# A change to a kernel

A Trainium2 kernel in raw Bass. Each change is traced through the code before it is run; then its result is given, and at the end why.

## The inputs

From the reference program:

~~~python
kernel_name = 'mk_perceiver_d1_seqx_r4_7c4dc3'
~~~

The reference program's inputs, by name, type and shape:

~~~text
x: float32 [1, 128, 256]
ctx_1024: float32 [1, 12544, 256]
L0_xattn_Wq: float32 [256, 256]
L0_xattn_bq: float32 [256]
L0_xattn_Wk: float32 [256, 256]
L0_xattn_bk: float32 [256]
L0_xattn_Wv: float32 [256, 256]
L0_xattn_bv: float32 [256]
L0_attn_w_ln1: float32 [256]
L0_attn_w_ln2: float32 [256]
L0_attn_W_qkvz: float32 [256, 3072]
L0_attn_W_ba: float32 [256, 16]
L0_attn_conv_w: float32 [2048, 4]
L0_attn_dt_bias: float32 [8]
L0_attn_A_log: float32 [8]
L0_attn_gate_norm_w: float32 [128]
L0_attn_W_out: float32 [1024, 256]
L0_attn_W_router: float32 [256, 8]
L0_attn_W_gate_e: float32 [8, 256, 128]
L0_attn_W_up_e: float32 [8, 256, 128]
L0_attn_W_down_e: float32 [8, 128, 256]
L0_ffn_rw1: float32 [256, 1024]
L0_ffn_rb1: float32 [1024]
L0_ffn_rw2: float32 [1024, 8]
L0_ffn_rb2: float32 [8]
L0_ffn_W1: float32 [8, 256, 1024]
L0_ffn_b1: float32 [8, 1024]
L0_ffn_W2: float32 [8, 1024, 256]
L0_ffn_b2: float32 [8, 256]
~~~

## The kernel

This version passes the check below. Parts that the changes do not touch are left out, as marked.

~~~python
from contextlib import ExitStack
import concourse.bass as bass
from concourse import mybir
P = 128
T = 128
D = 256
DC = D // P
S = 12544
GT = 7
NG = S // P // GT
RING = 4
GK = GT * P
HALF = GK // 2
NC = DC * GT
HK, HV = 4, 8
KEY, VAL = HK * P, HV * P
CONV = 2 * KEY + VAL
NCH = CONV // P
E = 8
FF = 1024
FC = FF // P
SLOTS = 4
LEVELS = 7
CHANNELS = (1, 0, 2, 3)
V_LEVEL = 3
CTX_BANKS = (0, 1, 7, 0)
LN_EPS, RMS_EPS = 1e-5, 1e-6
NORM = 1.0 / 16.0
# ... lines 29 to 31 left out
ALU = mybir.AluOpType
ACT = mybir.ActivationFunctionType
AX = mybir.AxisListType.X
def columns(sizes):
    at, out = 0, {}
    for name, n in sizes:
        out[name] = (at, at + n)
        at += n
    return out, at
EARLY, EARLY_N = columns([
# ... lines 42 to 47 left out
EARLY_CUTS = (0, EARLY["wq"][0], EARLY["wv"][0], EARLY_N)
LATE, LATE_USED = columns([
    ("qkvz", DC * (CONV + VAL)), ("ba", DC * 2 * HV), ("out", HV * D), ("gate", DC * E * P),
    ("up", DC * E * P), ("down", E * D), ("router", DC * E), ("rw1", DC * FF), ("rw2", FC * E)])
EXPERT_N = DC * FF + FC * D
LATE_PARTS = NG - RING
EARLY_SLOTS = 2
PART_N = -(-(LATE_USED + EARLY_SLOTS * EXPERT_N) // LATE_PARTS)
LATE_N = PART_N * LATE_PARTS
assert NG * GK == S
def perceiver(nc, early, late, experts, ctx, bv, b2, out):
    with ExitStack() as stack:
        def sb(name, cols, dt=F32, rows=P):
            return stack.enter_context(nc.sbuf_tensor(name, [rows, cols], dt))
        def sem(name):
            return stack.enter_context(nc.semaphore(name))
        E_sb = sb("early_sb", EARLY_N)
        W_sb = sb("late_sb", LATE_N)
        R1 = sb("ring", RING * GT * D)
        def parts(overlay, name, cols):
            return [overlay.enter_context(nc.sbuf_tensor(f"{name}_{part}", [P, cols], F32R)) for part in ("hi", "lo")]
        with ExitStack() as overlay:
            ctxN = parts(overlay, "ctx", 2 * GT * D)
        late_slots = sb("late_slots", (SLOTS - EARLY_SLOTS) * EXPERT_N)
        with ExitStack() as overlay:
            ctxT = parts(overlay, "ctxT", NC * P)
            G = parts(overlay, "G", D)
            PT = parts(overlay, "probsT", GK)
        R2 = sb("work", 8192)
        bv_sb = R2[0:1, 7296:7552]
        sixteenth = R2[0:1, 7552:7552 + P]
        gateT = R2[0:E, 2048:2048 + P]
        b2_sb = sb("b2_sb", D, rows=E)
        psum = stack.enter_context(nc.psum_tensor("psum", [P, 8, 512], F32))
        bank = [psum[:, i, :] for i in range(8)]
        def early_at(name):
            a, b = EARLY[name]
            return E_sb[:, a:b]
        def late_at(name, **kw):
            a, b = LATE[name]
            return W_sb[:, a:b].rearrange("p (c n) -> p c n", **kw)
        x = early_at("x")
        ident = early_at("ident")
        tri = early_at("tri")
        strict = early_at("strict")
        negmask = early_at("negmask")
        m0 = early_at("m0")
# ... lines 95 to 109 left out
        slots = [W_sb[:, LATE_USED + j * EXPERT_N:LATE_USED + (j + 1) * EXPERT_N] for j in range(EARLY_SLOTS)]
# ... lines 111 to 116 left out
        AW = R1[:, 0:2048].rearrange("p (h a t) -> p h a t", h=HV, a=2)
        DT = R1[:, 2048:3072].rearrange("p (h t) -> p h t", h=HV)
        gstrict = R1[:, 3072:4096].rearrange("p (h t) -> p h t", h=HV)
        X = R1[:, 4096:5120].rearrange("p (h t) -> p h t", h=HV)
        Y = R1[:, 5120:6144].rearrange("p (h t) -> p h t", h=HV)
        Bv = R1[:, 6144:7168].rearrange("p (h t) -> p h t", h=HV)
        qkvT = R2[:, 0:2048].rearrange("p (c t) -> p c t", c=NCH)
        squares = R2[:, 2048:3072].rearrange("p (c t) -> p c t", c=2 * HK)
        zs = R2[:, 3072:4096].rearrange("p (h t) -> p h t", h=HV)
        steps = [R2[:, 4096 + 1024 * i:5120 + 1024 * i].rearrange("p (h t) -> p h t", h=HV) for i in range(2)]
        delta = R2[:, 6144:7168].rearrange("p (h t) -> p h t", h=HV)
        core = R2[:, 7168:8192].rearrange("p (h t) -> p h t", h=HV)
        rawv = core
        tap = gstrict
        coreT = R1[:, 2048:3072].rearrange("p (h t) -> p h t", h=HV)
        gact = R1[:, 0:1024].rearrange("p (e i) -> p e i", e=E)
        prod = R1[:, 1024:2048].rearrange("p (e i) -> p e i", e=E)
        prodT = R1[:, 3072:4096].rearrange("p (e i) -> p e i", e=E)
        relT = R2[:, 0:1024].rearrange("p (c t) -> p c t", c=FC)
        hT = [R2[:, 4096 + 1024 * i:5120 + 1024 * i].rearrange("p (c t) -> p c t", c=FC) for i in range(2)]
        xn = sb("xn", D)
        xT = sb("xT", D)
        QT = R2[:, 6784:7040]
        OT = R2[:, 7040:7296]
        scratch = R2[:, 7680:7936]
        hh = sb("hh", D)
        O = sb("O", D)
        xb = sb("xb", D)
        x1 = sb("x1", D)
        h0, xh = x, xb
        smalls, SMALL_N = columns([
            ("stats", 6), ("mv", 2), ("sd", 2), ("rs", 2), ("qb", 1), ("M", 2), ("mx", 1), ("nb", 1), ("dm", 2),
            ("al", 2), ("rowsum", 2), ("l", 1), ("rl", 1), ("w1p", DC), ("w2p", DC), ("negA", HV), ("beta", HV),
            ("u", HV), ("au", HV), ("sp", HV), ("g", HV), ("ba", 2 * HV), ("n2", 2 * HK), ("kap", HV), ("ki", HK), ("kn", HK), ("eq", HK),
            ("ms", HV), ("f", HV), ("lg", E), ("top", 8), ("w", 2), ("th", 1), ("idf", 8), ("e1", E), ("e2", E),
            ("route", E), ("gate", E), ("eps", 4), ("dummy", 8), ("spare", 2)])
        sm = sb("smalls", SMALL_N)
        topi = sb("topi", 8, U32)
        def s_(name, a=0, b=None):
            lo, hi = smalls[name]
            return sm[:, lo + a:(hi if b is None else lo + b)]
        names = """early_in early3_in rows_in late_in out_done
            consts_set eps_set
            early2_in dve_chain act_chain pool_chain conv_v steps_zeroed y_free credit mx_done dm_done l_done exp_tab m_done y_ident cleared
            ln_var ln_sd ln_xn ln_T ln_xT q_ready q_done g_ready g_done qb_done bv_ready
            ctx_transposed ctxT_hi ctxT_lo ctx_hi ctx_lo probsT_hi scores_ready max_ready exp_done alpha_done probs_transposed probsT_lo pv_done acc_done
            o_T o_copied att_ready
            var1_done sd1_done xz_done xz_T xz_copied ba_done ba_read softplus_in u_ready eau_done ln1p_done g_done2 gs_done
            proj_bank tap0_done conv_done silu_done z_done zs_done
            beta_done sq_done n2_done n2_read kn_in kn_done decay_done dt_done gram_done aw_done vT_done bv_done
            y_init x_T x_init x_done t_mm t_done y_step y_done delta_mm delta_done o_mm osq_done ms_done f_sd f_done core_done core_done2 zo_done raw_v core_T coreT_done
            out_mm h_done hsq_done hsd_done x2_done x2_T x2_copied lg_mm th_in th_done route_done gu_mm gact_done prod_done prod_T prodT_done
            moe_mm x3_done ln3_sd xf_done xf_T xf_copied r1_mm rel_done rel_done2 sc_mm sc_in sc_th gate_done gate_T gateT_done b2_mm acc_init
            h_mm hT_done hT2_done y_mm y_added h0_done""".split()
        s = {n: sem(n) for n in names}
        ctx_in = [sem(f"ctx_in{r}") for r in range(RING)]
        slot_in = [sem(f"slot_in{r}") for r in range(SLOTS)]
        def half(t, c):
            return t[:, c * P:(c + 1) * P]
        block = stack.enter_context(nc.Block())
        @block.sync
        def _(sp):
            def early_part(i, done):
                at = slice(EARLY_CUTS[i], EARLY_CUTS[i + 1])
                sp.dma_start(E_sb[:, at], early[:, at]).then_inc(s[done], 16)
            early_part(0, "early_in")
            early_part(1, "early2_in")
            sp.dma_start(bv_sb[:, :], bv).then_inc(s["rows_in"], 16)
            sp.dma_start(b2_sb[:, :], b2).then_inc(s["rows_in"], 16)
            ctx_g = ctx.rearrange("(p g t) d -> p g (t d)", p=P, g=NG)
            R1g = R1[:, :].rearrange("p (r n) -> p r n", r=RING)
            def group(g, r):
                sp.dma_start(R1g[:, r, :], ctx_g[:, g, :]).then_inc(ctx_in[r], 16)
            def part(i):
                sp.dma_start(W_sb[:, bass.ts(i, PART_N)], late[i, :, :]).then_inc(s["late_in"], 16)
            group(0, 0)
            early_part(2, "early3_in")
            for r in range(1, RING):
                group(r, r)
            with sp.Fori(0, 2) as i:
                for r in range(RING):
                    part(i * RING + r)
                    sp.wait_ge(s["ctx_lo"], i * RING + (r + 1))
                    group(i * RING + (RING + r), r)
            for r in range(2):
                part(2 * RING + r)
                sp.wait_ge(s["ctx_lo"], 2 * RING + r + 1)
                group(3 * RING + r, r)
            sp.wait_ge(s["pv_done"], NG)
            for j in range(EARLY_SLOTS, SLOTS):
                sp.dma_start(slots[j], experts[j - EARLY_SLOTS, :, :]).then_inc(slot_in[j], 16)
            for j in range(SLOTS):
                sp.wait_ge(s["y_mm"], j + 3)
                sp.dma_start(slots[j], experts[SLOTS - EARLY_SLOTS + j, :, :]).then_inc(slot_in[j], 16)
            sp.wait_ge(s["m_done"], 1)
            sp.dma_start(out, O[:, :]).then_inc(s["out_done"], 16)
            sp.wait_ge(s["out_done"], 16)
        @block.gpsimd
        def _(pool):
            nc.gpsimd.memset(s_("eps", 0, 1), LN_EPS).then_inc(s["eps_set"], 1)
            nc.gpsimd.memset(s_("eps", 1, 2), LN_EPS * RMS_EPS).then_inc(s["eps_set"], 1)
            nc.gpsimd.memset(s_("eps", 2, 3), RMS_EPS).then_inc(s["eps_set"], 1)
            nc.gpsimd.memset(s_("eps", 3, 4), 1.0).then_inc(s["eps_set"], 1)
            nc.gpsimd.memset(sixteenth[:, :], NORM).then_inc(s["consts_set"], 1)
            nc.gpsimd.memset(O[:, :], 0.0).then_inc(s["consts_set"], 1)
            nc.gpsimd.memset(s_("l"), 0.0).then_inc(s["consts_set"], 1)
            nc.gpsimd.memset(s_("M", 0, 1), -3e38).then_inc(s["consts_set"], 1)
            def ctx_lo_parts(g, r):
                pool.wait_ge(s["ctx_hi"], g + 1)
                nc.gpsimd.tensor_tensor(ctxNv[1][:, r % 2], ring[:, r], ctxNv[0][:, r % 2], ALU.subtract).then_inc(s["ctx_lo"], 1)
            with pool.Fori(0, 3) as i:
                for j in range(RING):
                    ctx_lo_parts(i * RING + j, j)
            for g in range(3 * RING, NG):
                ctx_lo_parts(g, g % RING)
            pool.wait_ge(s["pv_done"], NG)
            pool.wait_ge(s["early_in"], 16)
            nc.gpsimd.tensor_copy(Y, ident.rearrange("p (a t) -> p a t", a=1).to_broadcast([P, HV, P])).then_inc(s["y_ident"], 1)
            for i in range(2):
                nc.gpsimd.memset(steps[i], 0.0).then_inc(s["steps_zeroed"], 1)
            for b in range(2):
                pool.wait_ge(s["raw_v"], b + 1)
                chunks = slice(2 * HK + 4 * b, 2 * HK + 4 * b + 4)
                for d in range(4):
                    w = conv_w[:, chunks, 3 - d:4 - d].to_broadcast([P, 4, T - d])
                    product = qkvT[:, chunks, :] if d == 0 else tap[:, 4 * b:4 * b + 4, d:T]
                    nc.gpsimd.tensor_tensor(product, rawv[:, 4 * b:4 * b + 4, 0:T - d], w, ALU.mult).then_inc(s["pool_chain"], 1)
                    pool.wait_ge(s["pool_chain"], 6 * b + max(1, 2 * d))
                    if d > 0:
                        nc.gpsimd.tensor_tensor(qkvT[:, chunks, d:T], qkvT[:, chunks, d:T], product, ALU.add)\
                            .then_inc(s["conv_v" if d == 3 else "pool_chain"], 1)
                        pool.wait_ge(s["conv_v"] if d == 3 else s["pool_chain"], b + 1 if d == 3 else 6 * b + 2 * d + 1)
            for lv in range(3, LEVELS):
                pool.wait_ge(s["y_step"], 2 * (lv - 2))
                nc.gpsimd.memset(steps[lv % 2], 0.0).then_inc(s["steps_zeroed"], 1)
        @block.tensor
        def _(pe):
            def transposes(pairs, done):
                for o, i in pairs:
                    last = nc.tensor.transpose(o, i, ident)
                last.then_inc(done, 1)
            def wide(o, lhs, rhs, n=DC):
                for c in range(n):
                    last = nc.tensor.matmul(o, lhs(c), rhs(c), start=(c == 0), stop=(c == n - 1))
                return last
            def ctx_transposes(g, r, quads):
                for q in quads:
                    if q == 3:
                        pe.wait_ge(s["ctxT_lo"], g * 4 + 1)
                    blocks = range(4 * q, min(4 * q + 4, NC))
                    transposes([(bank[CTX_BANKS[q]][:, (b % 4) * P:(b % 4 + 1) * P],
                                 ring[:, r, b % GT, (b // GT) * P:(b // GT + 1) * P]) for b in blocks],
                               s["ctx_transposed"])
# ... lines 270 to 274 left out
            pe.wait_ge(s["consts_set"], 4)
            nc.tensor.matmul(bank[3][:, 0:D], sixteenth[:, :], bv_sb[:, :], start=True, stop=True).then_inc(s["bv_ready"], 1)
            pe.wait_ge(s["ln_xT"], 1)
            for m in range(DC):
# ... lines 279 to 285 left out
            a = EARLY["bk"][0]
            wide(bank[6][:, D:D + 1], lambda c: half(QT, c), lambda c: E_sb[:, a + c:a + c + 1]).then_inc(s["g_ready"], 1)
            def scores(g, first=False):
                if not first:
                    pe.wait_ge(s["exp_done"], g)
                for hf in range(2):
                    pe.wait_ge(s["ctxT_lo"], g * 4 + (3 + hf))
                    terms = [(a, b, c) for a, b in ((0, 0), (1, 0), (0, 1)) for c in range(DC)]
                    for i, (a, b, c) in enumerate(terms):
                        last = nc.tensor.matmul(bank[2 + hf][:, 0:HALF], G[a][:, c * P:(c + 1) * P],
                                                ctxTv[b][:, c, hf * HALF:(hf + 1) * HALF], start=(i == 0), stop=(i == len(terms) - 1))
                last.then_inc(s["scores_ready"], 1)
            def probs_transposes(g, first=False):
                pe.wait_ge(s["exp_done"], g + 1)
                if not first:
                    pe.wait_ge(s["probsT_lo"], g * 2)
                for q, tiles in ((0, range(0, 4)), (1, range(4, 7))):
                    transposes([(bank[4 + q][:, (t % 4) * P:(t % 4 + 1) * P], probs[:, t * P:(t + 1) * P]) for t in tiles],
                               s["probs_transposed"])
# ... lines 305 to 323 left out
            with pe.Fori(0, 3) as i:
                for j in range(RING):
                    g = i * RING + (j + 1)
                    scores(g)
                    r = (j + 2) % RING
                    pe.wait_ge(ctx_in[r], i * 16 + (32 if j >= 2 else 16))
                    ctx_transposes(i * RING + (j + 2), r, range(3))
                    attend(i * RING + j, j)
# ... lines 332 to 346 left out
            def project(i):
                for k in range(4):
                    n = 4 * CHANNELS[i] + k
                    last = wide(bank[1 + i][:, k * P:(k + 1) * P], lambda c: w_qkvz[:, c, n * P:(n + 1) * P], lambda c: half(xT, c))
                last.then_inc(s["proj_bank"], 1)
            def project_z(b):
                wide(bank[5 + b][:, :], lambda c: half(xT, c),
                     lambda c: w_qkvz[:, c, CONV + 512 * b:CONV + 512 * (b + 1)]).then_inc(s["z_done"], 1)
# ... lines 355 to 369 left out
            def lengths(first):
                for c in range(first, first + HK):
                    last = nc.tensor.matmul(bank[0][:, c:c + 1], squares[:, c, :], ones[:, 0:1], start=True, stop=True)
                last.then_inc(s["n2_done"], 1)
            def gram(k, other):
                o = bank[1 + k // 2][:, (k % 2) * 256 + other * P:(k % 2) * 256 + (other + 1) * P]
                return nc.tensor.matmul(o, qkvT[:, HK + k, :], qkvT[:, HK + k if other == 0 else k, :], start=True, stop=True)
# ... lines 377 to 451 left out
            pe.wait_ge(s["x2_copied"], 1)
            wide(bank[1][:, D:D + E], lambda c: half(xT, c), lambda c: w_router[:, c, :]).then_inc(s["lg_mm"], 1)
            def gate_up(b, o, w):
                wide(bank[o + b][:, :], lambda c: half(xT, c), lambda c: w[:, c, 512 * b:512 * (b + 1)]).then_inc(s["gu_mm"], 1)
            def products(b):
                pe.wait_ge(s["prod_done"], 4 * b + 4)
                transposes([(bank[3 + b][:, k * P:(k + 1) * P], prod[:, 4 * b + k, :]) for k in range(4)], s["prod_T"])
            def downs(b):
                pe.wait_ge(s["prodT_done"], b + 1)
                for e in range(4 * b, 4 * b + 4):
                    last = nc.tensor.matmul(bank[0][:, 0:D], prodT[:, e, :], w_down[:, e, :], start=(e == 0), stop=(e == E - 1))
                return last
# ... lines 464 to 470 left out
            last = downs(1)
            last.then_inc(s["moe_mm"], 1)
            pe.wait_ge(s["xf_done"], 1)
            transposes([(half(bank[1], c), half(xn, c)) for c in range(DC)], s["xf_T"])
            pe.wait_ge(s["xf_copied"], 1)
            for n in range(FC):
                last = wide(half(bank[3 + n // 2], n % 2), lambda c: rw1[:, c, n * P:(n + 1) * P], lambda c: half(xT, c))
                if n % 2:
                    last.then_inc(s["r1_mm"], 1)
            for n in range(FC):
                if n % 4 == 0:
                    pe.wait_ge(s["rel_done"], n // 4 + 1)
                if n % 4 == 2:
                    pe.wait_ge(s["rel_done2"], n // 4 + 1)
                last = nc.tensor.matmul(bank[0][:, D:D + E], relT[:, n, :], rw2[:, n, :], start=(n == 0), stop=(n == FC - 1))
            last.then_inc(s["sc_mm"], 1)
            with pe.Fori(0, E // SLOTS) as i:
                for j in range(SLOTS):
                    w1 = slots[j][:, 0:DC * FF].rearrange("p (c n) -> p c n", c=DC)
                    w2 = slots[j][:, DC * FF:EXPERT_N].rearrange("p (c n) -> p c n", c=FC)
                    pe.wait_ge(slot_in[j], i * 16 + (1 if j < EARLY_SLOTS else 16))
                    for b in range(2):
                        for k in range(4):
                            n = 4 * b + k
                            last = wide(bank[3 + 2 * (j % 2) + b][:, k * P:(k + 1) * P], lambda c: w1[:, c, n * P:(n + 1) * P], lambda c: half(xT, c))
                        last.then_inc(s["h_mm"], 1)
                    pe.wait_ge(s["y_free"], i * SLOTS + (j + 1))
                    for n in range(FC):
                        if n == 0:
                            pe.wait_ge(s["hT_done"], i * SLOTS + (j + 1))
                        if n == FC // 2:
                            pe.wait_ge(s["hT2_done"], i * SLOTS + (j + 1))
                        last = nc.tensor.matmul(bank[1 + j % 2][:, 0:D], hT[j % 2][:, n, :], w2[:, n, :], start=(n == 0), stop=(n == FC - 1))
                    last.then_inc(s["y_mm"], 1)
            pe.wait_ge(s["gate_done"], 1)
            nc.tensor.transpose(bank[7][0:E, 0:P], s_("gate"), ident).then_inc(s["gate_T"], 1)
            pe.wait_ge(s["gateT_done"], 1)
            nc.tensor.matmul(bank[0][:, 0:D], gateT[:, :], b2_sb[:, :], start=True, stop=True).then_inc(s["b2_mm"], 1)
        @block.scalar
        def _(act):
            chain = [0]
            def link(ins):
                chain[0] += 1
                ins.then_inc(s["act_chain"], 1)
                act.wait_ge(s["act_chain"], chain[0])
            act.wait_ge(s["eps_set"], 4)
            nc.scalar.activation(s_("spare", 0, 1), s_("eps", 3, 4), ACT.Sqrt).then_inc(s["act_chain"], 1)
            chain[0] += 1
            act.wait_ge(s["early_in"], 16)
# ... lines 520 to 524 left out
            for m in range(DC):
                nc.scalar.activation(QT[:, m * P:(m + 1) * P], bank[5][:, m * P:(m + 1) * P], ACT.Identity,
                                     bias=E_sb[:, a + m:a + m + 1]).then_inc(s["q_done"], 1)
            def hi_parts(g, quads, first=False):
                if not first:
                    act.wait_ge(s["scores_ready"], g)
                for q in quads:
                    act.wait_ge(s["ctx_transposed"], g * 4 + (q + 1))
                    n = min(512, NC * P - 512 * q)
                    nc.scalar.activation(ctxT[0][:, 512 * q:512 * q + n], bank[CTX_BANKS[q]][:, 0:n], ACT.Copy).then_inc(s["ctxT_hi"], 1)
            def exps(g, b, first=False):
                act.wait_ge(s["max_ready"], g + 1)
                if not first:
                    act.wait_ge(s["probs_transposed"], g * 2)
                    act.wait_ge(s["acc_done"], g)
                nc.scalar.activation(probs[:, :].rearrange("p (z k) -> p z k", z=2), psum[:, 2:4, 0:HALF], ACT.Exp,
                                     bias=s_("nb"), accum_out=s_("rowsum", b, b + 1)).then_inc(s["exp_done"], 1)
                nc.scalar.activation(s_("al", b, b + 1), s_("dm", b, b + 1), ACT.Exp).then_inc(s["alpha_done"], 1)
            def ctx_hi_parts(g, r, first=False):
                if not first:
                    act.wait_ge(s["pv_done"], g - 1)
                nc.scalar.activation(ctxNv[0][:, r % 2], ring[:, r], ACT.Copy).then_inc(s["ctx_hi"], 1)
            def probs_hi_parts(g, first=False):
                if not first:
                    act.wait_ge(s["pv_done"], g)
                for q, tiles in ((0, 4), (1, 3)):
                    act.wait_ge(s["probs_transposed"], g * 2 + (q + 1))
                    nc.scalar.activation(probsT[0][:, 4 * q:4 * q + tiles, :], bank[4 + q][:, 0:tiles * P].rearrange("p (t q) -> p t q", q=T),
                                         ACT.Copy).then_inc(s["probsT_hi"], 1)
            hi_parts(0, range(4), first=True)
            hi_parts(1, range(3))
# ... lines 556 to 570 left out
            act.wait_ge(s["o_T"], 1)
            nc.scalar.activation(OT[:, :], bank[0][:, 0:D], ACT.Copy).then_inc(s["o_copied"], 1)
            act.wait_ge(s["var1_done"], 1)
            nc.scalar.activation(s_("sd", 0, 1), s_("mv", 1, 2), ACT.Sqrt, bias=s_("eps", 0, 1)).then_inc(s["sd1_done"], 1)
# ... lines 575 to 590 left out
            for i in range(2):
                act.wait_ge(s["conv_done"], i + 1)
                at = slice(4 * CHANNELS[i], 4 * CHANNELS[i] + 4)
                nc.scalar.activation(qkvT[:, at, :], qkvT[:, at, :], ACT.Silu).then_inc(s["silu_done"], 1)
                act.wait_ge(s["silu_done"], i + 1)
                nc.scalar.activation(squares[:, at, :], qkvT[:, at, :], ACT.Square).then_inc(s["sq_done"], 1)
                if i == 0:
                    nc.scalar.activation(s_("beta"), s_("ba", 0, HV), ACT.Tanh, scale=0.5).then_inc(s["beta_done"], 1)
                act.wait_ge(s["proj_bank"], 3 + i)
                nc.scalar.activation(rawv[:, 4 * i:4 * i + 4, :], bank[3 + i][:, :].rearrange("p (h t) -> p h t", h=4), ACT.Copy).then_inc(s["raw_v"], 1)
            for b in range(2):
                act.wait_ge(s["x_T"], b + 1)
                nc.scalar.activation(X[:, 4 * b:4 * b + 4, :], bank[3 + b][:, :].rearrange("p (h t) -> p h t", h=4), ACT.Copy).then_inc(s["x_init"], 1)
            for b in range(2):
                act.wait_ge(s["z_done"], b + 1)
                nc.scalar.activation(zs[:, 4 * b:4 * b + 4, :], bank[5 + b][:, :].rearrange("p (h t) -> p h t", h=4), ACT.Silu).then_inc(s["zs_done"], 1)
            for b in range(2):
                act.wait_ge(s["conv_v"], b + 1)
                at = slice(2 * HK + 4 * b, 2 * HK + 4 * b + 4)
                nc.scalar.activation(qkvT[:, at, :], qkvT[:, at, :], ACT.Silu).then_inc(s["silu_done"], 1)
            act.wait_ge(s["kn_in"], 1)
            link(nc.scalar.activation(s_("kn"), s_("n2", HK, 2 * HK), ACT.Sqrt, bias=s_("eps", 2, 3)))
# ... lines 613 to 618 left out
            for b in range(2):
                act.wait_ge(s["delta_mm"], b + 1)
                nc.scalar.activation(delta[:, 4 * b:4 * b + 4, :], bank[3 + b][:, :].rearrange("p (h t) -> p h t", h=4), ACT.Copy).then_inc(s["delta_done"], 1)
            act.wait_ge(s["o_mm"], 1)
            nc.scalar.activation(squares[:, 0:4, :], bank[5][:, :].rearrange("p (h t) -> p h t", h=4), ACT.Square).then_inc(s["osq_done"], 1)
# ... lines 624 to 648 left out
                                     scale=s_("rs", 0, 1)).then_inc(s["gact_done"], 1)
            for b in range(2):
                act.wait_ge(s["prod_T"], b + 1)
                nc.scalar.activation(prodT[:, 4 * b:4 * b + 4, :], bank[3 + b][:, :].rearrange("p (h t) -> p h t", h=4), ACT.Copy).then_inc(s["prodT_done"], 1)
            act.wait_ge(s["x3_done"], 1)
            nc.scalar.activation(s_("sd", 0, 1), s_("mv", 1, 2), ACT.Sqrt, bias=s_("eps", 0, 1)).then_inc(s["ln3_sd"], 1)
            a = EARLY["rb1"][0]
            for i in (1, 3):
                act.wait_ge(s["r1_mm"], i + 1)
                for n in (2 * i, 2 * i + 1):
                    last = nc.scalar.activation(relT[:, n, :], half(bank[3 + i], n % 2), ACT.Relu, bias=E_sb[:, a + n:a + n + 1])
                last.then_inc(s["rel_done2"], 1)
            act.wait_ge(s["sc_in"], 1)
            nc.scalar.activation(s_("th"), s_("dm", 0, 1), ACT.Tanh, scale=0.5).then_inc(s["sc_th"], 1)
            a = EARLY["b1"][0]
            with act.Fori(0, E // SLOTS) as i:
                for j in range(SLOTS):
                    act.wait_ge(s["h_mm"], i * 8 + (2 * j + 1))
                    act.wait_ge(s["y_mm"], i * SLOTS + (j + 1))
                    for k in range(4):
                        last = nc.scalar.activation(hT[j % 2][:, k, :], bank[3 + 2 * (j % 2)][:, k * P:(k + 1) * P], ACT.Relu,
                                                    bias=E_sb[:, bass.ds(i * (SLOTS * FC) + (a + j * FC + k), 1)])
                    last.then_inc(s["hT_done"], 1)
            act.wait_ge(s["gate_T"], 1)
            nc.scalar.activation(gateT[:, :], bank[7][0:E, 0:P], ACT.Copy).then_inc(s["gateT_done"], 1)
        @block.vector
        def _(dve):
            V = nc.vector
            chain = [0]
            def link(ins):
                chain[0] += 1
                ins.then_inc(s["dve_chain"], 1)
                dve.wait_ge(s["dve_chain"], chain[0])
            def moments(t):
                link(V.bn_stats(s_("stats"), t))
                return V.bn_aggr(s_("mv"), s_("stats"))
            def lo_parts(g, quads):
                for q in quads:
                    dve.wait_ge(s["ctxT_hi"], g * 4 + (q + 1))
                    n = min(512, NC * P - 512 * q)
                    at = slice(512 * q, 512 * q + n)
                    V.tensor_tensor(ctxT[1][:, at], bank[CTX_BANKS[q]][:, 0:n], ctxT[0][:, at], ALU.subtract).then_inc(s["ctxT_lo"], 1)
            V.memset(s_("dummy", 0, 1), 0.0).then_inc(s["y_free"], 2)
            V.memset(s_("dummy", 1, 2), 0.0).then_inc(s["y_mm"], 2)
            V.memset(s_("dummy", 2, 3), 0.0).then_inc(s["acc_done"], 1)
            for j in range(EARLY_SLOTS):
                V.memset(s_("dummy", 3 + j, 4 + j), 0.0).then_inc(slot_in[j], 1)
            dve.wait_ge(s["early_in"], 16)
            moments(x).then_inc(s["ln_var"], 1)
            dve.wait_ge(s["ln_sd"], 1)
            link(V.reciprocal(s_("rs", 0, 1), s_("sd", 0, 1)))
            V.tensor_scalar(xn[:, :], x, s_("mv", 0, 1), s_("rs", 0, 1), ALU.subtract, ALU.mult).then_inc(s["ln_xn"], 1)
            V.tensor_scalar(s_("w1p"), early_at("w_ln1"), 1.0, None, ALU.add).then_inc(s["dve_chain"], 1)
            V.tensor_scalar(s_("w2p"), early_at("w_ln2"), 1.0, None, ALU.add).then_inc(s["dve_chain"], 1)
            chain[0] += 2
            dve.wait_ge(s["ln_T"], 1)
            V.tensor_copy(xT[:, :], bank[4][:, 0:D]).then_inc(s["ln_xT"], 1)
            dve.wait_ge(s["bv_ready"], 1)
            V.tensor_tensor(xb[:, :], bank[3][:, 0:D], x, ALU.add).then_inc(s["g_done"], 1)
            lo_parts(0, range(2))
            dve.wait_ge(s["g_ready"], 1)
            V.tensor_copy(s_("qb"), bank[6][:, D:D + 1]).then_inc(s["g_done"], 1)
            link(V.tensor_copy(G[0][:, :], bank[6][:, 0:D]))
            V.tensor_tensor(G[1][:, :], bank[6][:, 0:D], G[0][:, :], ALU.subtract).then_inc(s["g_done"], 1)
            dve.wait_ge(s["g_done"], 3)
            dve.wait_ge(s["consts_set"], 4)
            def maxima(g, b):
                dve.wait_ge(s["scores_ready"], g + 1)
                V.tensor_reduce(s_("mx"), psum[:, 2:4, 0:HALF], mybir.AxisListType.XY, ALU.max).then_inc(s["mx_done"], 1)
                dve.wait_ge(s["mx_done"], g * 2 + 1)
                V.tensor_scalar(s_("M", 1 - b, 2 - b), s_("mx"), s_("qb"), s_("M", b, b + 1), ALU.add, ALU.max).then_inc(s["mx_done"], 1)
                dve.wait_ge(s["mx_done"], g * 2 + 2)
                V.tensor_tensor(s_("dm", b, b + 1), s_("M", b, b + 1), s_("M", 1 - b, 2 - b), ALU.subtract).then_inc(s["dm_done"], 1)
                V.tensor_tensor(s_("nb"), s_("qb"), s_("M", 1 - b, 2 - b), ALU.subtract).then_inc(s["max_ready"], 1)
            def accumulate(g, b):
                dve.wait_ge(s["pv_done"], g + 1)
                dve.wait_ge(s["acc_done"], g + 1)
                V.scalar_tensor_tensor(O[:, :], O[:, :], s_("al", b, b + 1), bank[6][:, 0:D], ALU.mult, ALU.add).then_inc(s["acc_done"], 1)
            def sums(g, b):
                dve.wait_ge(s["exp_done"], g + 1)
                dve.wait_ge(s["alpha_done"], g + 1)
                dve.wait_ge(s["l_done"], g)
                V.scalar_tensor_tensor(s_("l"), s_("l"), s_("al", b, b + 1), s_("rowsum", b, b + 1), ALU.mult, ALU.add).then_inc(s["l_done"], 1)
            def probs_lo_parts(g):
                for q, tiles in ((0, 4), (1, 3)):
                    dve.wait_ge(s["probsT_hi"], g * 2 + (q + 1))
                    V.tensor_tensor(probsT[1][:, 4 * q:4 * q + tiles, :], bank[4 + q][:, 0:tiles * P].rearrange("p (t q) -> p t q", q=T),
                                    probsT[0][:, 4 * q:4 * q + tiles, :], ALU.subtract).then_inc(s["probsT_lo"], 1)
            lo_parts(0, [2, 3])
            maxima(0, 0)
# ... lines 739 to 764 left out
            link(V.reciprocal(s_("rs"), s_("sd")))
            V.tensor_scalar(xn[:, :], x1[:, :], s_("mv", 0, 1), s_("rs", 1, 2), ALU.subtract, ALU.mult).then_inc(s["xz_done"], 1)
            V.tensor_scalar(h0[:, :], x1[:, :], s_("mv", 0, 1), s_("rs", 0, 1), ALU.subtract, ALU.mult).then_inc(s["h0_done"], 1)
            dve.wait_ge(s["xz_T"], 1)
            for c in range(DC):
# ... lines 770 to 786 left out
            def taps(i):
                dve.wait_ge(s["tap0_done"], i + 1)
                for d in (1, 2, 3):
                    for k in range(4):
                        n = 4 * CHANNELS[i] + k
                        last = V.scalar_tensor_tensor(qkvT[:, n, d:T], bank[1 + i][:, k * P:(k + 1) * P - d], conv_w[:, n, 3 - d:4 - d],
                                                      qkvT[:, n, d:T], ALU.mult, ALU.add)
                        last.then_inc(s["conv_done" if d == 3 and k == 3 else "dve_chain"], 1)
                    chain[0] += 4 if d < 3 else 3
                    dve.wait_ge(s["dve_chain"], chain[0])
# ... lines 797 to 832 left out
                def first(t, b, z):
                    return t[:, 4 * b:4 * b + 4, :].rearrange("p h (n z w) -> p h n z w", z=2, w=bs)[:, :, :, z, :]
                def four(t):
                    return t.rearrange("p (h n w) -> p h n w", h=4, w=bs)
# ... lines 837 to 849 left out
            for b in range(2):
# ... lines 851 to 854 left out
                V.scalar_tensor_tensor(ms, ms, 1.0 / P, s_("eq", 2 * b, 2 * b + 2).rearrange("p (k r) -> p k r", r=1).to_broadcast([P, 2, 2]),
                                       ALU.mult, ALU.add).then_inc(s["ms_done"], 1)
                V.tensor_tensor(core[:, 4 * b:4 * b + 4, :], bank[5 + b][:, :].rearrange("p (h t) -> p h t", h=4), zs[:, 4 * b:4 * b + 4, :],
                                ALU.mult).then_inc(s["zo_done"], 1)
# ... lines 859 to 868 left out
                chain[0] += 1
            dve.wait_ge(s["h0_done"], 1)
            dve.wait_ge(s["out_mm"], 1)
            V.tensor_tensor(hh[:, :], bank[0][:, 0:D], h0[:, :], ALU.add).then_inc(s["h_done"], 1)
            dve.wait_ge(s["h_done"], 1)
            dve.wait_ge(s["x2_T"], 1)
# ... lines 875 to 883 left out
            def gates(out, half_tanh, tanh_done, scale):
                link(V.max(s_("top"), s_("lg")))
                link(V.max_index(topi[:, :], s_("top"), s_("lg")))
                V.tensor_scalar(s_("dm", 0, 1), s_("top", 0, 1), s_("top", 1, 2), scale, ALU.subtract, ALU.mult).then_inc(s[half_tanh], 1)
                link(V.tensor_copy(s_("idf"), topi[:, :]))
                link(V.tensor_scalar(s_("e1"), early_at("iota"), s_("idf", 0, 1), None, ALU.is_equal))
                link(V.tensor_scalar(s_("e2"), early_at("iota"), s_("idf", 1, 2), None, ALU.is_equal))
                dve.wait_ge(s[tanh_done], 1)
                link(V.tensor_scalar(s_("w", 0, 1), s_("th"), 0.5, 0.5, ALU.mult, ALU.add))
                link(V.tensor_scalar(s_("w", 1, 2), s_("th"), -0.5, 0.5, ALU.mult, ALU.add))
                link(V.tensor_scalar(s_("e1"), s_("e1"), s_("w", 0, 1), None, ALU.mult))
                return V.scalar_tensor_tensor(out, s_("e2"), s_("w", 1, 2), s_("e1"), ALU.mult, ALU.add)
# ... lines 896 to 899 left out
            for b in range(2):
                dve.wait_ge(s["gact_done"], b + 1)
                dve.wait_ge(s["gu_mm"], 2 * b + 2)
                for k in range(4):
                    e = 4 * b + k
                    V.scalar_tensor_tensor(prod[:, e, :], gact[:, e, :], s_("route", e, e + 1), bank[5 + b][:, k * P:(k + 1) * P], ALU.mult, ALU.mult)\
                        .then_inc(s["prod_done"], 1)
            dve.wait_ge(s["moe_mm"], 1)
            link(V.tensor_tensor(O[:, :], bank[0][:, 0:D], xh[:, :], ALU.add))
            moments(O[:, :]).then_inc(s["x3_done"], 1)
            dve.wait_ge(s["ln3_sd"], 1)
            link(V.reciprocal(s_("rs", 0, 1), s_("sd", 0, 1)))
            V.tensor_scalar(xn[:, :], O[:, :], s_("mv", 0, 1), s_("rs", 0, 1), ALU.subtract, ALU.mult).then_inc(s["xf_done"], 1)
            dve.wait_ge(s["xf_T"], 1)
            V.tensor_copy(xT[:, :], bank[1][:, 0:D]).then_inc(s["xf_copied"], 1)
            a = EARLY["rb1"][0]
            for i in (0, 2):
                dve.wait_ge(s["r1_mm"], i + 1)
                for n in (2 * i, 2 * i + 1):
                    last = V.tensor_scalar(relT[:, n, :], half(bank[3 + i], n % 2), E_sb[:, a + n:a + n + 1], 0.0, ALU.add, ALU.max)
                last.then_inc(s["rel_done"], 1)
            dve.wait_ge(s["sc_mm"], 1)
            link(V.tensor_tensor(s_("lg"), bank[0][:, D:D + E], early_at("rb2"), ALU.add))
            gates(s_("gate"), "sc_in", "sc_th", 1.0).then_inc(s["gate_done"], 1)
            dve.wait_ge(s["gate_done"], 1)
            a = EARLY["b1"][0]
            gcol = smalls["gate"][0]
            with dve.Fori(0, E // SLOTS) as i:
                for j in range(SLOTS):
                    dve.wait_ge(s["h_mm"], i * 8 + (2 * j + 2))
                    dve.wait_ge(s["y_mm"], i * SLOTS + (j + 1))
                    for k in range(4):
                        last = V.tensor_scalar(hT[j % 2][:, 4 + k, :], bank[4 + 2 * (j % 2)][:, k * P:(k + 1) * P],
                                               E_sb[:, bass.ds(i * (SLOTS * FC) + (a + j * FC + 4 + k), 1)], 0.0, ALU.add, ALU.max)
                    last.then_inc(s["hT2_done"], 1)
                    dve.wait_ge(s["y_mm"], i * SLOTS + (j + 3))
                    V.scalar_tensor_tensor(O[:, :], bank[1 + j % 2][:, 0:D], sm[:, bass.ds(i * SLOTS + (gcol + j), 1)], O[:, :], ALU.mult, ALU.add)\
                        .then_inc(s["y_free"], 1)
                    dve.wait_ge(s["y_free"], i * SLOTS + (j + 3))
            dve.wait_ge(s["b2_mm"], 1)
            V.tensor_tensor(O[:, :], bank[0][:, 0:D], O[:, :], ALU.add).then_inc(s["m_done"], 1)
def _chunks(w):
    k, n = w.shape
    return w.reshape(k // P, P, n).transpose(1, 0, 2).reshape(P, -1)
def _constants():
    import numpy as np
    s, t = np.arange(P)[:, None], np.arange(P)[None, :]
    out = {
        "ident": (s == t), "tri": (s <= t), "strict": (s > t),
        "negmask": np.where(t < s, -1e30, 0.0),
        "m0": (s == 2 * np.arange(P // 2)[None, :]),
        "iota": np.broadcast_to(np.arange(E), (P, E)), "ones": np.ones((P, 1)),
    }
    masks = []
# ... lines 954 to 959 left out
def kernel(**inputs):
# ... lines 961 to 965 left out
    def rows(v):
        return np.broadcast_to(v[None, :], (P, v.shape[0]))
    def cols(v):
        return v.reshape(-1, P).T
    e = dict(c)
# ... lines 971 to 980 left out
    def by_input(w):
        return w.transpose(1, 0, 2).reshape(w.shape[1], -1)
    w1, w2 = a["L0_ffn_W1"], a["L0_ffn_W2"]
# ... lines 984 to 997 left out
    args = [nc.dram_tensor(k, v.shape, mybir.dt.from_np(v.dtype), kind="ExternalInput").ap() for k, v in arrays.items()]
    args.append(nc.dram_tensor("out_0", (1, T, D), F32, kind="ExternalOutput").ap().rearrange("b t d -> (b t) d"))
# ... lines 1000 to 1003 left out
~~~

## The check

Each version is built for the chip and then run in the instruction-level simulator with its race detector on. The run must end, and the outputs must be finite and agree with the reference within bounds. A version can fail by a data race, a semaphore race, a deadlock, NaN or inf, wrong values, a read of memory that it has not written, or a refusal by the build. The simulator fills memory that was never written with NaN and refuses most reads of bytes that still belong to an earlier tile.

## Change 1, to the kernel above

~~~diff
--- before.py
+++ after.py
@@ -63,6 +63,9 @@
             return stack.enter_context(nc.semaphore(name))
         E_sb = sb("early_sb", EARLY_N)
         W_sb = sb("late_sb", LATE_N)
+        with ExitStack() as overlay:
+            w2_hi, h_hi = [overlay.enter_context(nc.sbuf_tensor(name, [P, cols], F32R)) for name, cols in
+                           (("w2_hi", 2 * FC * D), ("h_hi", 2 * FF))]
         R1 = sb("ring", RING * GT * D)
         def parts(overlay, name, cols):
             return [overlay.enter_context(nc.sbuf_tensor(f"{name}_{part}", [P, cols], F32R)) for part in ("hi", "lo")]
@@ -73,10 +76,13 @@
             ctxT = parts(overlay, "ctxT", NC * P)
             G = parts(overlay, "G", D)
             PT = parts(overlay, "probsT", GK)
+        with ExitStack() as overlay:
+            w2_lo, h_lo = [overlay.enter_context(nc.sbuf_tensor(name, [P, cols], F32R)) for name, cols in
+                           (("w2_lo", 2 * FC * D), ("h_lo", 2 * FF))]
         R2 = sb("work", 8192)
         bv_sb = R2[0:1, 7296:7552]
         sixteenth = R2[0:1, 7552:7552 + P]
-        gateT = R2[0:E, 2048:2048 + P]
+        gateT = R2[0:E, 7168:7168 + P]
         b2_sb = sb("b2_sb", D, rows=E)
         psum = stack.enter_context(nc.psum_tensor("psum", [P, 8, 512], F32))
         bank = [psum[:, i, :] for i in range(8)]
@@ -132,8 +138,10 @@
         gact = R1[:, 0:1024].rearrange("p (e i) -> p e i", e=E)
         prod = R1[:, 1024:2048].rearrange("p (e i) -> p e i", e=E)
         prodT = R1[:, 3072:4096].rearrange("p (e i) -> p e i", e=E)
-        relT = R2[:, 0:1024].rearrange("p (c t) -> p c t", c=FC)
-        hT = [R2[:, 4096 + 1024 * i:5120 + 1024 * i].rearrange("p (c t) -> p c t", c=FC) for i in range(2)]
+        relT = R2[:, 6144:7168].rearrange("p (c t) -> p c t", c=FC)
+        h32 = R1[:, 6144:7168].rearrange("p (c t) -> p c t", c=FC)
+        hT = [part[:, :].rearrange("p (z c t) -> p z c t", z=2, c=FC) for part in (h_hi, h_lo)]
+        w2 = [part[:, :].rearrange("p (z c n) -> p z c n", z=2, c=FC) for part in (w2_hi, w2_lo)]
         xn = sb("xn", D)
         xT = sb("xT", D)
         QT = R2[:, 6784:7040]
@@ -167,12 +175,16 @@
             y_init x_T x_init x_done t_mm t_done y_step y_done delta_mm delta_done o_mm osq_done ms_done f_sd f_done core_done core_done2 zo_done raw_v core_T coreT_done
             out_mm h_done hsq_done hsd_done x2_done x2_T x2_copied lg_mm th_in th_done route_done gu_mm gact_done prod_done prod_T prodT_done
             moe_mm x3_done ln3_sd xf_done xf_T xf_copied r1_mm rel_done rel_done2 sc_mm sc_in sc_th gate_done gate_T gateT_done b2_mm acc_init
-            h_mm hT_done hT2_done y_mm y_added h0_done""".split()
+            h_mm w2_hi_done w2_lo_done h_act h_dve h_hi_done h_lo_done y_mm y_added h0_done""".split()
         s = {n: sem(n) for n in names}
         ctx_in = [sem(f"ctx_in{r}") for r in range(RING)]
         slot_in = [sem(f"slot_in{r}") for r in range(SLOTS)]
         def half(t, c):
             return t[:, c * P:(c + 1) * P]
+        def slot_full(i, j):
+            return i * 16 + (1 if j < EARLY_SLOTS else 16)
+        def slot_w2(j):
+            return slots[j][:, DC * FF:EXPERT_N].rearrange("p (c n) -> p c n", c=FC)
         block = stack.enter_context(nc.Block())
         @block.sync
         def _(sp):
@@ -249,6 +261,11 @@
             for lv in range(3, LEVELS):
                 pool.wait_ge(s["y_step"], 2 * (lv - 2))
                 nc.gpsimd.memset(steps[lv % 2], 0.0).then_inc(s["steps_zeroed"], 1)
+            with pool.Fori(0, E // SLOTS) as i:
+                for j in range(SLOTS):
+                    e = i * SLOTS + j
+                    pool.wait_ge(s["w2_hi_done"], e + 1)
+                    nc.gpsimd.tensor_tensor(w2[1][:, j % 2], slot_w2(j), w2[0][:, j % 2], ALU.subtract).then_inc(s["w2_lo_done"], 1)
         @block.tensor
         def _(pe):
             def transposes(pairs, done):
@@ -484,24 +501,31 @@
                     pe.wait_ge(s["rel_done2"], n // 4 + 1)
                 last = nc.tensor.matmul(bank[0][:, D:D + E], relT[:, n, :], rw2[:, n, :], start=(n == 0), stop=(n == FC - 1))
             last.then_inc(s["sc_mm"], 1)
+            def hidden(i, j):
+                w1 = slots[j][:, 0:DC * FF].rearrange("p (c n) -> p c n", c=DC)
+                pe.wait_ge(slot_in[j], slot_full(i, j))
+                for b in range(2):
+                    for k in range(4):
+                        n = 4 * b + k
+                        last = wide(bank[3 + 2 * (j % 2) + b][:, k * P:(k + 1) * P], lambda c: w1[:, c, n * P:(n + 1) * P], lambda c: half(xT, c))
+                    last.then_inc(s["h_mm"], 1)
+            def output(i, j):
+                e = i * SLOTS + j
+                pe.wait_ge(s["y_free"], e + 1)
+                pe.wait_ge(s["w2_lo_done"], e + 1)
+                terms = [(n, a, b) for half_ in (range(4), range(4, FC)) for a, b in ((0, 0), (1, 0), (0, 1)) for n in half_]
+                for t, (n, a, b) in enumerate(terms):
+                    if t % 12 == 0:
+                        pe.wait_ge(s["h_lo_done"], e * 2 + (t // 12 + 3))
+                    last = nc.tensor.matmul(bank[1 + j % 2][:, 0:D], hT[a][:, j % 2, n, :], w2[b][:, j % 2, n, :],
+                                            start=(t == 0), stop=(t == len(terms) - 1))
+                last.then_inc(s["y_mm"], 1)
             with pe.Fori(0, E // SLOTS) as i:
+                hidden(i, 0)
                 for j in range(SLOTS):
-                    w1 = slots[j][:, 0:DC * FF].rearrange("p (c n) -> p c n", c=DC)
-                    w2 = slots[j][:, DC * FF:EXPERT_N].rearrange("p (c n) -> p c n", c=FC)
-                    pe.wait_ge(slot_in[j], i * 16 + (1 if j < EARLY_SLOTS else 16))
-                    for b in range(2):
-                        for k in range(4):
-                            n = 4 * b + k
-                            last = wide(bank[3 + 2 * (j % 2) + b][:, k * P:(k + 1) * P], lambda c: w1[:, c, n * P:(n + 1) * P], lambda c: half(xT, c))
-                        last.then_inc(s["h_mm"], 1)
-                    pe.wait_ge(s["y_free"], i * SLOTS + (j + 1))
-                    for n in range(FC):
-                        if n == 0:
-                            pe.wait_ge(s["hT_done"], i * SLOTS + (j + 1))
-                        if n == FC // 2:
-                            pe.wait_ge(s["hT2_done"], i * SLOTS + (j + 1))
-                        last = nc.tensor.matmul(bank[1 + j % 2][:, 0:D], hT[j % 2][:, n, :], w2[:, n, :], start=(n == 0), stop=(n == FC - 1))
-                    last.then_inc(s["y_mm"], 1)
+                    if j < SLOTS - 1:
+                        hidden(i, j + 1)
+                    output(i, j)
             pe.wait_ge(s["gate_done"], 1)
             nc.tensor.transpose(bank[7][0:E, 0:P], s_("gate"), ident).then_inc(s["gate_T"], 1)
             pe.wait_ge(s["gateT_done"], 1)
@@ -661,14 +685,23 @@
             act.wait_ge(s["sc_in"], 1)
             nc.scalar.activation(s_("th"), s_("dm", 0, 1), ACT.Tanh, scale=0.5).then_inc(s["sc_th"], 1)
             a = EARLY["b1"][0]
+            act.wait_ge(s["moe_mm"], 1)
             with act.Fori(0, E // SLOTS) as i:
                 for j in range(SLOTS):
-                    act.wait_ge(s["h_mm"], i * 8 + (2 * j + 1))
-                    act.wait_ge(s["y_mm"], i * SLOTS + (j + 1))
+                    e = i * SLOTS + j
+                    act.wait_ge(slot_in[j], slot_full(i, j))
+                    act.wait_ge(s["y_mm"], e + 1)
+                    nc.scalar.activation(w2[0][:, j % 2], slot_w2(j), ACT.Copy).then_inc(s["w2_hi_done"], 1)
+                    act.wait_ge(s["h_mm"], e * 2 + 1)
+                    act.wait_ge(s["h_lo_done"], e * 2 + 1)
                     for k in range(4):
-                        last = nc.scalar.activation(hT[j % 2][:, k, :], bank[3 + 2 * (j % 2)][:, k * P:(k + 1) * P], ACT.Relu,
+                        last = nc.scalar.activation(h32[:, k, :], bank[3 + 2 * (j % 2)][:, k * P:(k + 1) * P], ACT.Relu,
                                                     bias=E_sb[:, bass.ds(i * (SLOTS * FC) + (a + j * FC + k), 1)])
-                    last.then_inc(s["hT_done"], 1)
+                    last.then_inc(s["h_act"], 1)
+                    act.wait_ge(s["h_act"], e + 1)
+                    nc.scalar.activation(hT[0][:, j % 2, 0:4, :], h32[:, 0:4, :], ACT.Copy).then_inc(s["h_hi_done"], 1)
+                    act.wait_ge(s["h_dve"], e + 1)
+                    nc.scalar.activation(hT[0][:, j % 2, 4:8, :], h32[:, 4:8, :], ACT.Copy).then_inc(s["h_hi_done"], 1)
             act.wait_ge(s["gate_T"], 1)
             nc.scalar.activation(gateT[:, :], bank[7][0:E, 0:P], ACT.Copy).then_inc(s["gateT_done"], 1)
         @block.vector
@@ -690,6 +723,7 @@
                     V.tensor_tensor(ctxT[1][:, at], bank[CTX_BANKS[q]][:, 0:n], ctxT[0][:, at], ALU.subtract).then_inc(s["ctxT_lo"], 1)
             V.memset(s_("dummy", 0, 1), 0.0).then_inc(s["y_free"], 2)
             V.memset(s_("dummy", 1, 2), 0.0).then_inc(s["y_mm"], 2)
+            V.memset(s_("dummy", 5, 6), 0.0).then_inc(s["h_lo_done"], 2)
             V.memset(s_("dummy", 2, 3), 0.0).then_inc(s["acc_done"], 1)
             for j in range(EARLY_SLOTS):
                 V.memset(s_("dummy", 3 + j, 4 + j), 0.0).then_inc(slot_in[j], 1)
@@ -924,18 +958,28 @@
             dve.wait_ge(s["gate_done"], 1)
             a = EARLY["b1"][0]
             gcol = smalls["gate"][0]
+            def add_output(i, j):
+                e = i * SLOTS + j
+                dve.wait_ge(s["y_mm"], e + 3)
+                dve.wait_ge(s["y_free"], e + 2)
+                V.scalar_tensor_tensor(O[:, :], bank[1 + j % 2][:, 0:D], sm[:, bass.ds(i * SLOTS + (gcol + j), 1)], O[:, :], ALU.mult, ALU.add)\
+                    .then_inc(s["y_free"], 1)
             with dve.Fori(0, E // SLOTS) as i:
                 for j in range(SLOTS):
-                    dve.wait_ge(s["h_mm"], i * 8 + (2 * j + 2))
-                    dve.wait_ge(s["y_mm"], i * SLOTS + (j + 1))
-                    for k in range(4):
-                        last = V.tensor_scalar(hT[j % 2][:, 4 + k, :], bank[4 + 2 * (j % 2)][:, k * P:(k + 1) * P],
-                                               E_sb[:, bass.ds(i * (SLOTS * FC) + (a + j * FC + 4 + k), 1)], 0.0, ALU.add, ALU.max)
-                    last.then_inc(s["hT2_done"], 1)
-                    dve.wait_ge(s["y_mm"], i * SLOTS + (j + 3))
-                    V.scalar_tensor_tensor(O[:, :], bank[1 + j % 2][:, 0:D], sm[:, bass.ds(i * SLOTS + (gcol + j), 1)], O[:, :], ALU.mult, ALU.add)\
-                        .then_inc(s["y_free"], 1)
-                    dve.wait_ge(s["y_free"], i * SLOTS + (j + 3))
+                    e = i * SLOTS + j
+                    dve.wait_ge(s["h_mm"], e * 2 + 2)
+                    dve.wait_ge(s["h_lo_done"], e * 2 + 2)
+                    for k in range(4, FC):
+                        last = V.tensor_scalar(h32[:, k, :], bank[4 + 2 * (j % 2)][:, (k - 4) * P:(k - 3) * P],
+                                               E_sb[:, bass.ds(i * (SLOTS * FC) + (a + j * FC + k), 1)], 0.0, ALU.add, ALU.max)
+                    last.then_inc(s["h_dve"], 1)
+                    for b in range(2):
+                        at = slice(4 * b, 4 * b + 4)
+                        dve.wait_ge(s["h_hi_done"], e * 2 + (b + 1))
+                        V.tensor_tensor(hT[1][:, j % 2, at, :], h32[:, at, :], hT[0][:, j % 2, at, :], ALU.subtract).then_inc(s["h_lo_done"], 1)
+                    if j > 0:
+                        add_output(i, j - 1)
+                add_output(i, SLOTS - 1)
             dve.wait_ge(s["b2_mm"], 1)
             V.tensor_tensor(O[:, :], bank[0][:, 0:D], O[:, :], ALU.add).then_inc(s["m_done"], 1)
 def _chunks(w):
~~~

### Trace

1. Hunks in order.
- Allocation, first hunk: `w2_hi` (2*8*256 = 4096 columns) and `h_hi` (2048) are F32R views, allocated and released before `R1`.
- Allocation, second hunk: `w2_lo` and `h_lo`, same sizes, released before `R2`. `gateT` moves to R2 column 7168.
- Views: `relT` moves to R2[6144:7168]; `h32` is R1[6144:7168]; `hT` and `w2` become hi/lo lists with index z.
- Names: `hT_done`, `hT2_done` go; `w2_hi_done`, `w2_lo_done`, `h_act`, `h_dve`, `h_hi_done`, `h_lo_done` come. Helpers `slot_full` and `slot_w2` are added.
- Pool: a loop writes `w2[1]`.
- PE: `hidden` and `output`, one expert of lookahead, 24 matmuls per output; banks 1 to 6.
- ACT: wait on `moe_mm`, the copy into `w2[0]`, `h32` first half, two `hT[0]` copies.
- DVE: `h_lo_done` seeded with 2; then `h32` second half, `hT[1]`, and `add_output` delayed by one expert. The trailing `y_free` wait goes.

2. Do the overlays fit? `R1` has 4*7*256 = 7168 columns. `w2_hi` and `h_hi` take 0:4096 and 4096:6144, so `h32` at 6144:7168 is disjoint. `R2` has 8192: `w2_lo` 0:4096, `h_lo` 4096:6144, `relT` 6144:7168, `gateT` 7168:7296. All are disjoint, and no pool of bytes grows, since each overlay is smaller than the buffer that follows it. Four semaphores are added on balance.

3. Could old data in those bytes still be in use? `gact`, `prod`, `prodT` and `coreT` lie in R1[0:4096]. The last reads of `prodT` end in `moe_mm`, and ACT waits for `moe_mm`, besides having passed `sc_in`, which follows `sc_mm`. DVE's reads of `gact` lead to `prod_done` and so to PE. In R2, Pool's first write follows `w2_hi_done`, hence the same point. `relT` replaces `delta` and `QT`, which belong to finished stages; `relT` itself is read before `sc_mm`. Closed.

4. Does ACT read slots 0 and 1 before the late DMA has landed? `slot_full(0, 0)` is 1, met by DVE's seed alone. ACT has however passed `sc_in`, which follows PE's reads of `rw1` and `rw2`. PE's `late_in` wait is in lines left out, but the printed stretch from `sc_mm` to the loop holds none, and PE already read these slots there. The order passes through PE. For trip 1, 1 + 16 = 17 matches `i * 16 + 1`; slots 2 and 3 need 16 and 32.

5. Refill of slot j: sync waits `y_mm >= j + 3`, that is output j finished (2 seeded). Output j waited `w2_lo_done`, which followed Pool's read and, through `w2_hi_done`, ACT's. `hidden(0, j)` precedes `output(0, j)` on PE, where matmuls complete in program order. Closed.

6. Reuse of the z buffers. Expert e on ACT waits `y_mm >= e + 1`: for e = 2, 3, so output 0 is done. That frees `w2[0]` and `hT[0]` of z = 0. Pool's `w2[1]` write inherits this from `w2_hi_done`, and DVE's `hT[1]` write from `h_hi_done`. For e = 7 the value is 8, output 5 done. Right.

7. `h32`. ACT for e waits `h_lo_done >= 2e + 1`; at e = 1 that is 3, the first lo of expert 0, whose operands were those of ACT's first copy. DVE waits `2e + 2`; at e = 1 that is 4, both lo parts done, the second having followed ACT's second copy. Reads: ACT copies 0:4 after `h_act`, 4:8 after `h_dve`; DVE's lo parts wait `h_hi_done` 2e + 1 and 2e + 2. Each write is waited for before its read. Closed.

8. PE counts. `terms` has 2*3*4 = 24 entries; t = 0 waits 2e + 3, t = 12 waits 2e + 4. With 2 seeded these are the first and second lo of e. Each half uses its own n, hi*hi, lo*hi, hi*lo; the 24 matmuls have one start and one stop. `hidden(e + 1)` overwrites banks last read for e - 1; PE has passed output e - 1, which waited for both of its lo parts, so those reads are over. Banks 1 and 2: output e waits `y_free >= e + 1`, that is add e - 2 done. No bank is shared while open.

9. Deadlock? Trip e = 0: hidden(0), hidden(1); ACT needs seeds 1 and 1; DVE needs `h_mm` 2; lo parts reach 4; output 0 runs; DVE does expert 1 and then add 0 (`y_mm` 3, `y_free` 2). Output 2 needs `y_free` 3, from add 0. ACT at e = 2 needs `y_mm` 3. At e = 4, `slot_in[0]` 17 needs only `y_mm` 3. Add 3 needs `y_mm` 6 and `y_free` 5. At the end outputs give `y_mm` 10. No cycle.

10. Operands: Pool reads and writes SBUF only; ACT and DVE writes of F32R are of the kind already used by `ctx_hi_parts` and `lo_parts`, with matching [128, 8, 256] and [128, 4, 128] shapes. `dummy` column 5 is not one of the seeded columns 0 to 4.

11. Accumulator `O` and its removed wait. The old loop ended each expert with `dve.wait_ge(s["y_free"], i * SLOTS + (j + 3))`, so each add had completed before DVE went on. The new `add_output` waits `y_free >= e + 2` before the add, and nothing after. For add 1: 3, so add 0 is complete; for add 7: `y_free >= 9`, so add 6 is complete. Add 7 raises it to 10. Which wait needs 10?

12. After the loop comes `dve.wait_ge(s["b2_mm"], 1)` and then `V.tensor_tensor(O[:, :], bank[0][:, 0:D], O[:, :], ALU.add)`, which reads and rewrites what add 7 writes. Does `b2_mm` follow add 7? PE's last `y_free` wait is in `output(1, 3)`, value 8, met by add 5. After it PE waits `gate_done`, older, and `gateT_done`, which ACT raises after `gate_T` and its own loop; ACT waits `h_dve` 8 at most, issued before add 7. So no wait anywhere covers `y_free` 10.

13. Does DVE's queue order it? The Trainium skill (VectorE: DVE Perf Modes) states that the drain does not make a same-engine read-after-write safe, and measures stale tails of the previous output with no semaphore between. The Fori end shows no wait on add 7 in the code. A wait on `b2_mm` gives time, not order. The pair stays unordered on every schedule.

14. Weighing: overlays, slot refill, z buffers, banks and counts all close. One fault is left, met at the very end: the final addition to `O` has no completed-write order after the eighth expert's add, because the wait that closed each expert was folded into the start of the next add. The values would probably come out right in a timed run; the detector is expected to report the access to `O`. The forecast is a data race.

Verdict before the run: it fails with a data race (chance of passing: 10 in 100).

### Result

The version failed with a data race.

~~~text
RaceCondition: Single-core race (core 0)
READ(O) without proper synchronization with prior op WRITE(O) which is DVE instruction #396, but this READ is only synchronized with DVE instructions through #395.
Prior Instruction I-2694 : DVE TensorScalarPtr out=[dt.float32@O_set:[[256, 128], [1, 256]]] in=[dt.float32@psum_set+1024:[[4096, 128], [1, 256]], dt.float32@smalls_set:R[DVE_tmp_2699][[210, 128], [1, 1]], dt.float32@O_set:[[256, 128], [1, 256]]] op0=AluOpType.mult reverse0=False op1=AluOpType.add reverse1=False apply_transpose=False is_tensor_scalar_addr=False is_scalar_tensor_tensor=True is_tensor_tensor_scan=False negate_second_output=False  update:S[y_free]++1
Current Instruction I-2704 : DVE TensorTensor wait:S[b2_mm]>=1 out=[dt.float32@O_set:[[256, 128], [1, 256]]] in=[dt.float32@psum_set:[[4096, 128], [1, 256]], dt.float32@O_set:[[256, 128], [1, 256]]] op=AluOpType.add  update:S[m_done]++1
~~~

## Trying a fix

Steps 11 to 13 found this: I-2704, waiting only on `b2_mm`, reads `O` while I-2694, DVE instruction #396 and the eighth add, is covered only through #395. The repair is to supply a wait for `y_free` at 2 + 8 = 10 before that read.

~~~diff
--- before.py
+++ after.py
@@ -981,4 +981,5 @@
                         add_output(i, j - 1)
                 add_output(i, SLOTS - 1)
+            dve.wait_ge(s["y_free"], E + 2)
             dve.wait_ge(s["b2_mm"], 1)
             V.tensor_tensor(O[:, :], bank[0][:, 0:D], O[:, :], ALU.add).then_inc(s["m_done"], 1)
~~~

The seed gives `y_free` 2 and the eight adds bring it to 10, so `E + 2` is reached only when add 7 has completed; the final addition then follows its write of `O`. Add 7 needs only `y_mm` 10 and `y_free` 9, so the wait closes no cycle. The output DMA already waits for `m_done`. What remains is a wrong value hidden by the stop, which is unlikely. Chance of passing: 91 in 100.

The patched version passed the check.

The run confirms that a wait for 10 before the closing addition cures the fault, with outputs within bounds. It adds one wait, no more order than the read of `O` needs, and keeps the lookahead and the hi/lo parts whole. The overlays, counts and bank reuse passed only as parts of this one version; none was tested alone, and the patched version was not run on a chip.

## Why change 1 failed

The rule that decides the case is the check's own: a read must be ordered after the completed write, even on one engine. The Trainium skill's VectorE page agrees that the drain does not make a same-engine read-after-write safe. Before the change, `dve.wait_ge(s["y_free"], i * SLOTS + (j + 3))` closed each expert, the last time with 10.

On a chip the hazard is real by that page, which measured stale reads between consecutive ops. Whether the `b2_mm` wait would usually leave enough time is not run.

The trace in hindsight. The forecast of a data race was right, and steps 11 to 13 decided it. Step 4 rests on left-out lines for PE's `late_in` wait, and step 3 for earlier stages; the patched version's pass settles both for the check. Step 14's remark that the values would probably come out right without the wait stays untested, since the failing run stopped at the race.

To carry over. When a wait on an accumulator is moved from after each update to before the next one, check that the first reader after the loop is still ordered after the last update, by a wait for the final count, by an explicit drain, or through an engine that waited for it. Same-engine order does not supply this, nor does a wait on another engine's work that no chain of waits orders after the last update.
